# A change to a kernel

A Trainium2 kernel in Tile for eight cores. Each change is traced through the code before it is run; then its result is given, and at the end why.

## The inputs

From the reference program:

~~~python
kernel_name = 'mk_recurrent_d1_jaxref_r2_e43003'
_drawn_inputs = setup_float32
def setup_float32(seed: int=0):
    np.random.seed(seed)
    _w = jnp.asarray
    def _L0_attn_setup():
        import jax, jax.numpy as jnp
        import numpy as np
        B, C, L = (64, 256, 2048)
        key = jax.random.key(0)
        x = jax.random.normal(key, (B, C, L), dtype=jnp.float32)
        return {'x': x}
    _L0_attn_in = _L0_attn_setup()
    def _L0_ffn_setup():
        import jax, jax.numpy as jnp
        import numpy as np
        def sparsemax(z):
            E = z.shape[-1]
            z_sorted = -jnp.sort(-z, axis=-1)
            z_cum = jnp.cumsum(z_sorted, axis=-1)
            k = jnp.arange(1, E + 1, dtype=z.dtype)
            support = 1.0 + k * z_sorted > z_cum
            k_z = jnp.sum(support, axis=-1, keepdims=True)
            tau_sum = jnp.take_along_axis(z_cum, k_z.astype(jnp.int32) - 1, axis=-1)
            tau = (tau_sum - 1.0) / k_z.astype(z.dtype)
            return jnp.maximum(z - tau, 0.0)
        key = jax.random.key(0)
        ks = jax.random.split(key, 6)
        B, S, D_IN, D_OUT, E, R = (8, 1024, 2048, 2048, 8, 16)
        x = jax.random.normal(ks[0], (B, S, D_IN), dtype=jnp.float32)
        W_base = jax.random.normal(ks[1], (D_OUT, D_IN), dtype=jnp.float32) * D_IN ** (-0.5)
        b_base = jax.random.normal(ks[2], (D_OUT,), dtype=jnp.float32) * 0.01
        W_router = jax.random.normal(ks[3], (E, D_IN), dtype=jnp.float32) * D_IN ** (-0.5)
        b_router = jnp.zeros((E,), dtype=jnp.float32)
        lora_A = jax.random.normal(ks[4], (E, D_IN, R), dtype=jnp.float32) * D_IN ** (-0.5)
        lora_B = jnp.zeros((E, R, D_OUT), dtype=jnp.float32)
        return {'x': x, 'W_base': W_base, 'b_base': b_base, 'W_router': W_router, 'b_router': b_router, 'lora_A': lora_A, 'lora_B': lora_B}
    _L0_ffn_in = _L0_ffn_setup()
    _d = {'L0_attn_x': _L0_attn_in['x'], 'L0_ffn_W_base': _L0_ffn_in['W_base'], 'L0_ffn_b_base': _L0_ffn_in['b_base'], 'L0_ffn_W_router': _L0_ffn_in['W_router'], 'L0_ffn_b_router': _L0_ffn_in['b_router'], 'L0_ffn_lora_A': _L0_ffn_in['lora_A'], 'L0_ffn_lora_B': _L0_ffn_in['lora_B']}
    _x0 = _d['L0_attn_x']
    _d['L0_attn_x'] = jax.random.normal(jax.random.fold_in(jax.random.key(0), 1), (2, 2048, 2048), dtype=_x0.dtype)
    del _x0
    return _d
def setup_float32(seed=0):
    import zlib
    import numpy as np
    out = dict(_drawn_inputs(seed))
    spreads = {'L0_ffn_b_router': (0.0, 0.658), 'L0_ffn_lora_B': (0.0, 0.1)}
    factors = {'L0_ffn_b_base': 8.0}
    for name, (base, spread) in spreads.items():
        noise = np.random.default_rng([zlib.crc32(name.encode()), seed]).standard_normal(out[name].shape)
        drawn = base * np.exp(spread * noise) if base else spread * noise
        out[name] = jnp.asarray(drawn.astype(out[name].dtype))
    for name, factor in factors.items():
        out[name] = (out[name] * factor).astype(out[name].dtype)
    return out
def setup_inputs():
    return {k: jnp.asarray(v).astype(jnp.bfloat16) for k, v in setup_float32(0).items()}
~~~

## The kernel

This version passes the check below.

~~~python
from concourse import mybir, bass
from concourse.libnrt import PhysicalAddress, get_dma_mask_from_physical, logical_to_physical_core_id
BF = mybir.dt.bfloat16
F32 = mybir.dt.float32
ACT = mybir.ActivationFunctionType
ALU = mybir.AluOpType
AX = mybir.AxisListType
ET = mybir.EngineType
P = 128
D = 2048
KT = 16
NQ = 4
QW = 512
JW = 64
NT = 4
E = 8
R = 16
EPS = 1e-5
def input_shard_spec():
    return {"L0_attn_x": (None, ("core_a", "core_b", "hbm"), None)}
def kernel(tc, ins, outs):
    nc = tc.nc
    x_d = ins["L0_attn_x"]
    W_d = ins["L0_ffn_W_base"]
    b_d = ins["L0_ffn_b_base"]
    Wr_d = ins["L0_ffn_W_router"]
    br_d = ins["L0_ffn_b_router"]
    A_d = ins["L0_ffn_lora_A"]
    B_d = ins["L0_ffn_lora_B"]
    out = outs[0]
    out_v = out.rearrange("n (r ct p) (q c) -> n ct q p r c", r=8, ct=2, q=NQ)
    groups = [list(range(8))]
    pid = nc.scalar.partition_id()
    with (
        tc.sbuf_pool(name="const", bufs=1) as cp,
        tc.sbuf_pool(name="big", bufs=1) as big,
        tc.sbuf_pool(name="work", bufs=2) as wk,
        tc.sbuf_pool(name="small", bufs=1) as sm,
        tc.psum_pool(name="pt", bufs=2) as pt_pool,
        tc.psum_pool(name="ph", bufs=1) as ph_pool,
        tc.psum_pool(name="pg", bufs=1) as pg_pool,
        tc.psum_pool(name="pm", bufs=4) as pm_pool,
        tc.tile_pool(name="dram", bufs=1, space=bass.MemoryType.DRAM) as dp,
    ):
        w_nat = [big.tile([P, D], BF, name=f"w_nat{h}") for h in range(2)]
        x_sb = [big.tile([P, D], BF, name=f"x{t}") for t in range(NT)]
        for h in range(2):
            if h == 1:
                break
            for qq in range(2):
                q = h * 2 + qq
                nc.scalar.dma_start(
                    out=w_nat[h][qq * JW:(qq + 1) * JW, :],
                    in_=W_d[bass.ds(pid * JW + q * QW, JW), :],
                )
        for t in range(NT):
            n, ct = divmod(t, 2)
            nc.sync.dma_start(out=x_sb[t][:], in_=x_d[n, ct * P:(ct + 1) * P, :])
        for qq in range(2):
            q = 2 + qq
            nc.scalar.dma_start(
                out=w_nat[1][qq * JW:(qq + 1) * JW, :],
                in_=W_d[bass.ds(pid * JW + q * QW, JW), :],
            )
        a_nat = big.tile([P, E, KT, R], BF, name="a_nat")
        nc.sync.dma_start(out=a_nat[:], in_=A_d.rearrange("e (p k) r -> p e k r", p=P))
        r_nat = sm.tile([P, E, KT], BF, name="r_nat")
        nc.sync.dma_start(out=r_nat[:], in_=Wr_d.rearrange("e (p k) -> p e k", p=P))
        br_bc = sm.tile([P, E], BF, name="br_bc")
        nc.sync.dma_start(out=br_bc[:], in_=br_d[:].unsqueeze(0).broadcast_to([P, E]))
        B_sb = cp.tile([P, D], BF, name="B_sb")
        nc.sync.dma_start(out=B_sb[:], in_=B_d.rearrange("e r o -> (e r) o"))
        b_bc = cp.tile([P, D], BF, name="b_bc")
        nc.sync.dma_start(out=b_bc[:], in_=b_d[:].unsqueeze(0).broadcast_to([P, D]))
        idf = cp.tile([P, P], F32, name="idf")
        nc.gpsimd.memset(idf[:], 1.0)
        nc.gpsimd.affine_select(
            out=idf[:], in_=idf[:], pattern=[[-1, P]], base=0, channel_multiplier=1,
            compare_op=ALU.is_equal, fill=0.0,
        )
        idb = cp.tile([P, P], BF, name="idb")
        nc.gpsimd.tensor_copy(out=idb[:], in_=idf[:])
        ones1 = sm.tile([P, 1], BF, name="ones1")
        nc.gpsimd.memset(ones1[:], 1.0)
        nhalf = sm.tile([P, 1], F32, name="nhalf")
        nc.gpsimd.memset(nhalf[:], -0.5)
        smask = sm.tile([P, NT, E], F32, name="smask")
        nc.gpsimd.memset(smask[:], 1.0)
        nc.gpsimd.memset(smask[:, :, 0:1], 0.0)
        invk = sm.tile([P, NT, E], F32, name="invk")
        for e in range(E):
            nc.gpsimd.memset(invk[:, :, e:e + 1], 1.0 / (e + 1))
        acomb = cp.tile([P, KT, E * R + E], BF, name="acomb")
        nc.gpsimd.tensor_copy(
            out=acomb[:, :, 0:E * R].rearrange("p k (e r) -> p k e r", e=E),
            in_=a_nat[:].rearrange("p e k r -> p k e r"),
        )
        nc.gpsimd.tensor_copy(
            out=acomb[:, :, E * R:], in_=r_nat[:].rearrange("p e k -> p k e"),
        )
        wsend = [big.tile([P, 2, KT, JW], BF, name=f"wsend{h}") for h in range(2)]
        wT = [big.tile([P, 8, KT, JW], BF, name=f"wT{q}") for q in range(NQ)]
        gT = sm.tile([KT, 2, P], F32, name="gT")
        gall = sm.tile([KT, 8, 2, P], F32, name="gall")
        rdr = [dp.tile([7, P, QW], BF, name=f"rdr{i}") for i in range(NQ * NT)]
        def w_transpose(h):
            src = w_nat[h][:].rearrange("p (d k) -> p k d", k=KT)
            for half in range(2):
                ps = pt_pool.tile([P, 8, P], BF, name="pt")
                for kk in range(8):
                    nc.tensor.transpose(ps[:, kk, :], src[:, half * 8 + kk, :], idb[:])
                dst = wsend[h][:, :, half * 8:(half + 1) * 8, :].rearrange("p q k j -> p k q j")
                srcp = ps[:].rearrange("p k (q j) -> p k q j", q=2)
                if half == 0:
                    nc.vector.tensor_copy(out=dst, in_=srcp)
                else:
                    nc.scalar.copy(out=dst, in_=srcp)
        xn = [big.tile([P, D], BF, name=f"xn{t}") for t in range(NT)]
        xT = big.tile([P, KT, NT * P], BF, name="xT")
        def stats(t):
            mv = sm.tile([P, 2], F32, name=f"mv{t}")
            rstd = sm.tile([P, 1], F32, name=f"rstd{t}")
            if t % 2 == 0:
                st = sm.tile([P, 4, 6], F32, name=f"st{t}")
                for c in range(4):
                    nc.vector.bn_stats(out=st[:, c, :], in_=x_sb[t][:, c * 512:(c + 1) * 512])
                nc.vector.bn_aggr(out=mv[:], in_=st[:].rearrange("p a b -> p (a b)"))
                nc.vector.tensor_scalar(out=rstd[:], in0=mv[:, 1:2], scalar1=EPS, scalar2=None, op0=ALU.add)
            else:
                junk = wk.tile([P, D], BF, name="junk", bufs=1)
                sums = sm.tile([P, 2], F32, name=f"sums{t}")
                negm = sm.tile([P, 1], F32, name=f"negm{t}")
                nc.scalar.activation(junk[:], x_sb[t][:], ACT.Copy, accum_out=sums[:, 0:1])
                nc.vector.tensor_scalar(out=mv[:, 0:1], in0=sums[:, 0:1], scalar1=1.0 / D, scalar2=None, op0=ALU.mult)
                nc.vector.tensor_scalar(out=negm[:], in0=sums[:, 0:1], scalar1=-1.0 / D, scalar2=None, op0=ALU.mult)
                nc.scalar.activation(junk[:], x_sb[t][:], ACT.Square, bias=negm[:], accum_out=sums[:, 1:2])
                nc.vector.tensor_scalar(out=rstd[:], in0=sums[:, 1:2], scalar1=1.0 / D, scalar2=EPS, op0=ALU.mult, op1=ALU.add)
            nc.gpsimd.tensor_tensor(out=rstd[:], in0=rstd[:], in1=nhalf[:], op=ALU.pow)
            nc.vector.tensor_scalar(out=xn[t][:], in0=x_sb[t][:], scalar1=mv[:, 0:1], scalar2=rstd[:], op0=ALU.subtract, op1=ALU.mult)
        def x_transpose(t):
            src = xn[t][:].rearrange("p (d k) -> p k d", k=KT)
            for half in range(2):
                ps = pt_pool.tile([P, 8, P], BF, name="pt")
                for kk in range(8):
                    nc.tensor.transpose(ps[:, kk, :], src[:, half * 8 + kk, :], idb[:])
                dst = xT[:, half * 8:(half + 1) * 8, t * P:(t + 1) * P]
                if half == 0:
                    nc.vector.tensor_copy(out=dst, in_=ps[:])
                else:
                    nc.scalar.copy(out=dst, in_=ps[:])
        h_sb = sm.tile([P, NT, E * R], F32, name="h_sb")
        z = sm.tile([P, NT, E], F32, name="z")
        def lora_a(t):
            ps = ph_pool.tile([P, E * R + E], F32, name="ph")
            for k in range(KT):
                nc.tensor.matmul(ps[:], xT[:, k, t * P:(t + 1) * P], acomb[:, k, :], start=(k == 0), stop=(k == KT - 1))
            nc.vector.tensor_copy(out=h_sb[:, t, :], in_=ps[:, 0:E * R])
            nc.vector.tensor_tensor(out=z[:, t, :], in0=ps[:, E * R:], in1=br_bc[:], op=ALU.add)
        with tc.collective(
            replica_groups=groups,
            shared_outs=[w[:] for w in wT] + [gall[:]] + [r[:] for r in rdr],
            sems=NQ + 1 + NQ * NT,
        ) as cc:
            def gather_w(q):
                inc = cc.remote_dma_broadcast_einops(
                    wT[q][:].rearrange("p r k j -> p r (k j)"),
                    wsend[q // 2][:, q % 2].rearrange("p k j -> p (k j)"),
                    remote_sem=cc.sems[q], repeat="R p f -> S p R f",
                )
                cc.wait_inc(cc.sems[q], inc, acquire=[wT[q][:]])
            w_transpose(0)
            for q in range(2):
                gather_w(q)
            for t in range(NT):
                stats(t)
            for t in range(2):
                x_transpose(t)
            w_transpose(1)
            for q in range(2, NQ):
                gather_w(q)
            for t in range(2, NT):
                x_transpose(t)
            for t in range(NT):
                lora_a(t)
            zs = sm.tile([P, NT, E], F32, name="zs")
            for t in range(NT):
                nc.vector.max(out=zs[:, t, :], in_=z[:, t, :])
            zc = sm.tile([P, NT, E], F32, name="zc")
            nc.vector.tensor_tensor_scan(
                out=zc[:].rearrange("p t e -> p (t e)"), data0=smask[:].rearrange("p t e -> p (t e)"),
                data1=zs[:].rearrange("p t e -> p (t e)"), initial=0.0, op0=ALU.mult, op1=ALU.add,
            )
            nc.vector.scalar_tensor_tensor(out=zc[:], in0=zc[:], scalar=-1.0, in1=invk[:], op0=ALU.add, op1=ALU.mult)
            tau = sm.tile([P, NT], F32, name="tau")
            nc.vector.tensor_reduce(out=tau[:], in_=zc[:], axis=AX.X, op=ALU.max)
            wgt = sm.tile([P, NT, E], F32, name="wgt")
            nc.vector.tensor_tensor(out=wgt[:], in0=z[:], in1=tau[:].unsqueeze(2).broadcast_to([P, NT, E]), op=ALU.subtract)
            nc.vector.tensor_scalar(out=wgt[:], in0=wgt[:], scalar1=0.0, scalar2=None, op0=ALU.max)
            hw = sm.tile([P, NT, E * R], BF, name="hw")
            nc.vector.tensor_tensor(
                out=hw[:].rearrange("p t (e r) -> p (t e) r", e=E),
                in0=h_sb[:].rearrange("p t (e r) -> p (t e) r", e=E),
                in1=wgt[:].rearrange("p t e -> p (t e)").unsqueeze(2).broadcast_to([P, NT * E, R]),
                op=ALU.mult,
            )
            hwT = cp.tile([P, NT, P], BF, name="hwT")
            psh = pt_pool.tile([P, 8, P], BF, name="pt")
            for t in range(NT):
                nc.tensor.transpose(psh[:, t, :], hw[:, t, :], idb[:])
            nc.vector.tensor_copy(out=hwT[:], in_=psh[:, 0:NT, :])
            Dt = [big.tile([P, D], BF, name=f"D{ct}") for ct in range(2)]
            psg = pg_pool.tile([P, 2, KT], F32, name="pg")
            prods = {}
            for ct in range(2):
                nc.vector.tensor_tensor(out=Dt[ct][:], in0=xn[2 + ct][:], in1=xn[ct][:], op=ALU.subtract)
                for n in range(2):
                    pr = big.tile([P, D], BF, name=f"prod{n}{ct}")
                    prods[n, ct] = pr
                    nc.vector.tensor_tensor(out=pr[:], in0=xn[n * 2 + ct][:], in1=Dt[ct][:], op=ALU.mult)
            def gram():
                for n in range(2):
                    for k in range(KT):
                        for ct in range(2):
                            nc.tensor.matmul(psg[:, n, k:k + 1], prods[n, ct][:, k * P:(k + 1) * P], ones1[:], start=(ct == 0), stop=(ct == 1))
                g_sb = sm.tile([P, 2, KT], F32, name="g_sb")
                nc.vector.tensor_copy(out=g_sb[:], in_=psg[:])
                psgt = pg_pool.tile([KT, 2, P], F32, name="pg")
                for n in range(2):
                    nc.tensor.transpose(psgt[:, n, :], g_sb[:, n, :], idf[:])
                nc.vector.tensor_copy(out=gT[:], in_=psgt[:])
                inc = cc.remote_dma_broadcast_einops(
                    gall[:].rearrange("k r n f -> k r (n f)"), gT[:].rearrange("k n f -> k (n f)"),
                    remote_sem=cc.sems[NQ], repeat="R p f -> S p R f",
                )
                cc.wait_inc(cc.sems[NQ], inc, acquire=[gall[:]])
                gs = sm.tile([KT, 2 * P], F32, name="gs")
                nc.vector.tensor_reduce(out=gs[:], in_=gall[:].rearrange("k r n f -> k (n f) r"), axis=AX.X, op=ALU.add)
                nc.scalar.activation(gs[:], gs[:], ACT.Tanh, scale=0.5 / (D ** 0.5))
                qv = sm.tile([KT, 2, P], BF, name="qv")
                for n in range(2):
                    nc.vector.tensor_scalar(
                        out=qv[:, n, :], in0=gs[:, n * P:(n + 1) * P], scalar1=0.5, scalar2=0.5 if n == 0 else -0.5,
                        op0=ALU.mult, op1=ALU.add,
                    )
                q_dr = dp.tile([2, D], BF, name="q_dr")
                nc.sync.dma_start(out=q_dr[:].rearrange("n (k f) -> k n f", k=KT), in_=qv[:])
                Q_bc = big.tile([P, 2, D], BF, name="Q_bc")
                nc.sync.dma_start(out=Q_bc[:], in_=q_dr[:].unsqueeze(0).broadcast_to([P, 2, D]))
                for t in range(NT):
                    n, ct = divmod(t, 2)
                    pr = prods[n, ct]
                    nc.vector.tensor_tensor(out=pr[:], in0=Q_bc[:, n, :], in1=Dt[ct][:], op=ALU.mult)
                    nc.vector.scalar_tensor_tensor(out=xn[t][:], in0=xn[t][:], scalar=2.0, in1=pr[:], op0=ALU.mult, op1=ALU.add)
            def main(q, t):
                ps = pm_pool.tile([P, QW], F32, name="pm")
                for k in range(KT):
                    nc.tensor.matmul(ps[:].rearrange("p (r j) -> p r j", r=8), xT[:, k, t * P:(t + 1) * P], wT[q][:, :, k, :], start=(k == 0), stop=False)
                nc.tensor.matmul(ps[:], hwT[:, t, :], B_sb[:, q * QW:(q + 1) * QW], start=False, stop=True)
                f = wk.tile([P, QW], F32, name="f")
                nc.vector.tensor_tensor(out=f[:], in0=ps[:], in1=b_bc[:, q * QW:(q + 1) * QW], op=ALU.add)
                g = wk.tile([P, QW], BF, name="g")
                nc.scalar.activation(g[:], f[:], ACT.Silu)
                return g
            def finish(q, t, g):
                n, ct = divmod(t, 2)
                o = wk.tile([P, QW], BF, name="o", bufs=4)
                nc.vector.tensor_tensor(out=o[:], in0=g[:], in1=xn[t][:, q * QW:(q + 1) * QW], op=ALU.mult)
                nc.vector.tensor_tensor(out=o[:], in0=o[:], in1=x_sb[t][:, q * QW:(q + 1) * QW], op=ALU.add)
                i = q * NT + t
                sem = cc.sems[NQ + 1 + i]
                for arm in tc.SwitchCoreId([ET.Pool, ET.SP], n=128):
                    r = arm.logical % 8
                    root = PhysicalAddress.from_phys(logical_to_physical_core_id(arm.logical - r, arm.node_id_4))
                    if r:
                        mask = get_dma_mask_from_physical(arm.pa.phys, root.phys)
                        low, c = 0, 0
                        for bit in range(16):
                            if mask >> bit & 1 and c < 8:
                                low |= 1 << bit
                                c += 1
                        cc.remote_dma(rdr[i][r - 1], o[:], remote_sem=sem, pid=root.pnc, routing_id=root.rid, dma_engine_mask=low)
                    else:
                        nc.sync.dma_start(out=out_v[n, ct, q, :, 0, :], in_=o[:])
                        cc.wait_inc(sem, 7 * 8, acquire=[rdr[i][:]])
                        nc.sync.dma_start(out=out_v[n, ct, q, :, 1:8, :], in_=rdr[i][:].rearrange("r p c -> p r c"))
            pend = [main(0, 0)]
            gram()
            finish(0, 0, pend[0])
            for q in range(NQ):
                for t in range(NT):
                    if (q, t) != (0, 0):
                        finish(q, t, main(q, t))
~~~

## The check

Each version is built for the chip and then run in the instruction-level simulator with its race detector on. The run must end, and the outputs must be finite and agree with the reference within bounds. A version can fail by a data race, a semaphore race, a deadlock, NaN or inf, wrong values, a read of memory that it has not written, or a refusal by the build. The simulator fills memory that was never written with NaN and refuses most reads of bytes that still belong to an earlier tile. Tile gives a tile its slot at its first write; tiles of one tag take their slots in the order in which the code first writes them, while other ready work may be reordered; a deadlock over slots is found when the kernel is built.

## Change 1, to the kernel above

~~~diff
--- before.py
+++ after.py
@@ -2,6 +2,7 @@
 from concourse.libnrt import PhysicalAddress, get_dma_mask_from_physical, logical_to_physical_core_id
 BF = mybir.dt.bfloat16
 F32 = mybir.dt.float32
+I32 = mybir.dt.int32
 ACT = mybir.ActivationFunctionType
 ALU = mybir.AluOpType
 AX = mybir.AxisListType
@@ -30,11 +31,11 @@
     out = outs[0]
     out_v = out.rearrange("n (r ct p) (q c) -> n ct q p r c", r=8, ct=2, q=NQ)
     groups = [list(range(8))]
-    pid = nc.scalar.partition_id()
+    pid = nc.sync.partition_id()
     with (
         tc.sbuf_pool(name="const", bufs=1) as cp,
         tc.sbuf_pool(name="big", bufs=1) as big,
-        tc.sbuf_pool(name="work", bufs=2) as wk,
+        tc.sbuf_pool(name="work", bufs=4) as wk,
         tc.sbuf_pool(name="small", bufs=1) as sm,
         tc.psum_pool(name="pt", bufs=2) as pt_pool,
         tc.psum_pool(name="ph", bufs=1) as ph_pool,
@@ -42,32 +43,33 @@
         tc.psum_pool(name="pm", bufs=4) as pm_pool,
         tc.tile_pool(name="dram", bufs=1, space=bass.MemoryType.DRAM) as dp,
     ):
-        w_nat = [big.tile([P, D], BF, name=f"w_nat{h}") for h in range(2)]
+        def tmp4(name):
+            return wk.tile([P, D], BF, name="tmp4", bufs=6)
+        ORDER = [0, 2, 1, 3]
+        w_nat = [tmp4(f"w_nat{h}") for h in range(2)]
         x_sb = [big.tile([P, D], BF, name=f"x{t}") for t in range(NT)]
-        for h in range(2):
-            if h == 1:
-                break
-            for qq in range(2):
-                q = h * 2 + qq
-                nc.scalar.dma_start(
-                    out=w_nat[h][qq * JW:(qq + 1) * JW, :],
-                    in_=W_d[bass.ds(pid * JW + q * QW, JW), :],
-                )
-        for t in range(NT):
+        def load_x(t):
             n, ct = divmod(t, 2)
             nc.sync.dma_start(out=x_sb[t][:], in_=x_d[n, ct * P:(ct + 1) * P, :])
-        for qq in range(2):
-            q = 2 + qq
-            nc.scalar.dma_start(
-                out=w_nat[1][qq * JW:(qq + 1) * JW, :],
+        def load_w(q):
+            nc.sync.dma_start(
+                out=w_nat[q // 2][(q % 2) * JW:(q % 2 + 1) * JW, :],
                 in_=W_d[bass.ds(pid * JW + q * QW, JW), :],
             )
-        a_nat = big.tile([P, E, KT, R], BF, name="a_nat")
-        nc.sync.dma_start(out=a_nat[:], in_=A_d.rearrange("e (p k) r -> p e k r", p=P))
+        load_x(0)
+        load_w(0)
+        load_w(1)
+        load_x(2)
+        load_x(1)
+        load_x(3)
+        a_nat = tmp4("a_nat")[:].rearrange("p (e k r) -> p e k r", e=E, k=KT)
+        nc.sync.dma_start(out=a_nat, in_=A_d.rearrange("e (p k) r -> p e k r", p=P))
         r_nat = sm.tile([P, E, KT], BF, name="r_nat")
         nc.sync.dma_start(out=r_nat[:], in_=Wr_d.rearrange("e (p k) -> p e k", p=P))
         br_bc = sm.tile([P, E], BF, name="br_bc")
         nc.sync.dma_start(out=br_bc[:], in_=br_d[:].unsqueeze(0).broadcast_to([P, E]))
+        load_w(2)
+        load_w(3)
         B_sb = cp.tile([P, D], BF, name="B_sb")
         nc.sync.dma_start(out=B_sb[:], in_=B_d.rearrange("e r o -> (e r) o"))
         b_bc = cp.tile([P, D], BF, name="b_bc")
@@ -79,30 +81,25 @@
             compare_op=ALU.is_equal, fill=0.0,
         )
         idb = cp.tile([P, P], BF, name="idb")
-        nc.gpsimd.tensor_copy(out=idb[:], in_=idf[:])
+        nc.vector.tensor_copy(out=idb[:], in_=idf[:])
         ones1 = sm.tile([P, 1], BF, name="ones1")
-        nc.gpsimd.memset(ones1[:], 1.0)
-        nhalf = sm.tile([P, 1], F32, name="nhalf")
-        nc.gpsimd.memset(nhalf[:], -0.5)
+        nc.vector.memset(ones1[:], 1.0)
         smask = sm.tile([P, NT, E], F32, name="smask")
-        nc.gpsimd.memset(smask[:], 1.0)
-        nc.gpsimd.memset(smask[:, :, 0:1], 0.0)
+        nc.vector.memset(smask[:], 1.0)
+        nc.vector.memset(smask[:, :, 0:1], 0.0)
         invk = sm.tile([P, NT, E], F32, name="invk")
         for e in range(E):
-            nc.gpsimd.memset(invk[:, :, e:e + 1], 1.0 / (e + 1))
-        acomb = cp.tile([P, KT, E * R + E], BF, name="acomb")
-        nc.gpsimd.tensor_copy(
-            out=acomb[:, :, 0:E * R].rearrange("p k (e r) -> p k e r", e=E),
-            in_=a_nat[:].rearrange("p e k r -> p k e r"),
-        )
-        nc.gpsimd.tensor_copy(
-            out=acomb[:, :, E * R:], in_=r_nat[:].rearrange("p e k -> p k e"),
-        )
+            nc.vector.memset(invk[:, :, e:e + 1], 1.0 / (e + 1))
+        warm = sm.tile([P, 1], F32, name="warm")
+        nc.vector.memset(warm[:], 0.0)
+        nc.scalar.activation(warm[:], warm[:], ACT.Silu)
         wsend = [big.tile([P, 2, KT, JW], BF, name=f"wsend{h}") for h in range(2)]
         wT = [big.tile([P, 8, KT, JW], BF, name=f"wT{q}") for q in range(NQ)]
         gT = sm.tile([KT, 2, P], F32, name="gT")
         gall = sm.tile([KT, 8, 2, P], F32, name="gall")
-        rdr = [dp.tile([7, P, QW], BF, name=f"rdr{i}") for i in range(NQ * NT)]
+        NSB = 2
+        rdr = [dp.tile([7, P, QW], BF, name=f"rdr{i}") for i in range(NQ * NT - NSB)]
+        rsb = [big.tile([P, 7, QW], BF, name=f"rsb{i}") for i in range(NSB)]
         def w_transpose(h):
             src = w_nat[h][:].rearrange("p (d k) -> p k d", k=KT)
             for half in range(2):
@@ -112,31 +109,43 @@
                 dst = wsend[h][:, :, half * 8:(half + 1) * 8, :].rearrange("p q k j -> p k q j")
                 srcp = ps[:].rearrange("p k (q j) -> p k q j", q=2)
                 if half == 0:
-                    nc.vector.tensor_copy(out=dst, in_=srcp)
+                    nc.vector.tensor_scalar(out=dst, in0=srcp, scalar1=0.5, scalar2=None, op0=ALU.mult)
                 else:
-                    nc.scalar.copy(out=dst, in_=srcp)
+                    nc.scalar.mul(dst, srcp, 0.5)
         xn = [big.tile([P, D], BF, name=f"xn{t}") for t in range(NT)]
         xT = big.tile([P, KT, NT * P], BF, name="xT")
         def stats(t):
             mv = sm.tile([P, 2], F32, name=f"mv{t}")
-            rstd = sm.tile([P, 1], F32, name=f"rstd{t}")
+            v = sm.tile([P, 1], F32, name=f"v{t}")
             if t % 2 == 0:
                 st = sm.tile([P, 4, 6], F32, name=f"st{t}")
                 for c in range(4):
                     nc.vector.bn_stats(out=st[:, c, :], in_=x_sb[t][:, c * 512:(c + 1) * 512])
                 nc.vector.bn_aggr(out=mv[:], in_=st[:].rearrange("p a b -> p (a b)"))
-                nc.vector.tensor_scalar(out=rstd[:], in0=mv[:, 1:2], scalar1=EPS, scalar2=None, op0=ALU.add)
+                mean = mv[:, 0:1]
+                nc.vector.tensor_scalar(out=v[:], in0=mv[:, 1:2], scalar1=EPS, scalar2=None, op0=ALU.add)
             else:
-                junk = wk.tile([P, D], BF, name="junk", bufs=1)
+                junk = xn[t]
                 sums = sm.tile([P, 2], F32, name=f"sums{t}")
                 negm = sm.tile([P, 1], F32, name=f"negm{t}")
                 nc.scalar.activation(junk[:], x_sb[t][:], ACT.Copy, accum_out=sums[:, 0:1])
-                nc.vector.tensor_scalar(out=mv[:, 0:1], in0=sums[:, 0:1], scalar1=1.0 / D, scalar2=None, op0=ALU.mult)
-                nc.vector.tensor_scalar(out=negm[:], in0=sums[:, 0:1], scalar1=-1.0 / D, scalar2=None, op0=ALU.mult)
+                nc.scalar.mul(negm[:], sums[:, 0:1], -1.0 / D)
                 nc.scalar.activation(junk[:], x_sb[t][:], ACT.Square, bias=negm[:], accum_out=sums[:, 1:2])
-                nc.vector.tensor_scalar(out=rstd[:], in0=sums[:, 1:2], scalar1=1.0 / D, scalar2=EPS, op0=ALU.mult, op1=ALU.add)
-            nc.gpsimd.tensor_tensor(out=rstd[:], in0=rstd[:], in1=nhalf[:], op=ALU.pow)
-            nc.vector.tensor_scalar(out=xn[t][:], in0=x_sb[t][:], scalar1=mv[:, 0:1], scalar2=rstd[:], op0=ALU.subtract, op1=ALU.mult)
+                nc.vector.tensor_scalar(out=mv[:, 0:1], in0=negm[:], scalar1=-1.0, scalar2=None, op0=ALU.mult)
+                mean = mv[:, 0:1]
+                nc.vector.tensor_scalar(out=v[:], in0=sums[:, 1:2], scalar1=1.0 / D, scalar2=EPS, op0=ALU.mult, op1=ALU.add)
+            nh = sm.tile([P, 1], F32, name=f"nh{t}")
+            nc.vector.tensor_scalar(out=nh[:], in0=v[:], scalar1=-0.5, scalar2=None, op0=ALU.mult)
+            sh = sm.tile([P, 1], I32, name=f"sh{t}")
+            nc.vector.tensor_scalar(out=sh[:], in0=v[:].bitcast(I32), scalar1=1, scalar2=None, op0=ALU.logical_shift_right)
+            y = sm.tile([P, 1], F32, name=f"y{t}")
+            nc.vector.tensor_scalar(out=y[:].bitcast(I32), in0=sh[:], scalar1=-1.0, scalar2=float(0x5f3759df), op0=ALU.mult, op1=ALU.add)
+            u = sm.tile([P, 1], F32, name=f"u{t}")
+            for it in range(3):
+                nc.vector.tensor_scalar(out=u[:], in0=y[:], scalar1=y[:], scalar2=nh[:], op0=ALU.mult, op1=ALU.mult)
+                nc.vector.tensor_scalar(out=y[:], in0=u[:], scalar1=1.5, scalar2=y[:], op0=ALU.add, op1=ALU.mult)
+            nc.vector.tensor_scalar(out=y[:], in0=y[:], scalar1=2.0, scalar2=None, op0=ALU.mult)
+            nc.vector.tensor_scalar(out=xn[t][:], in0=x_sb[t][:], scalar1=mean, scalar2=y[:], op0=ALU.subtract, op1=ALU.mult)
         def x_transpose(t):
             src = xn[t][:].rearrange("p (d k) -> p k d", k=KT)
             for half in range(2):
@@ -150,15 +159,18 @@
                     nc.scalar.copy(out=dst, in_=ps[:])
         h_sb = sm.tile([P, NT, E * R], F32, name="h_sb")
         z = sm.tile([P, NT, E], F32, name="z")
+        acomb = cp.tile([P, KT, E * R + E], BF, name="acomb")
         def lora_a(t):
             ps = ph_pool.tile([P, E * R + E], F32, name="ph")
             for k in range(KT):
                 nc.tensor.matmul(ps[:], xT[:, k, t * P:(t + 1) * P], acomb[:, k, :], start=(k == 0), stop=(k == KT - 1))
             nc.vector.tensor_copy(out=h_sb[:, t, :], in_=ps[:, 0:E * R])
             nc.vector.tensor_tensor(out=z[:, t, :], in0=ps[:, E * R:], in1=br_bc[:], op=ALU.add)
+        def last_on(engine):
+            return next(i for i in reversed(nc.cur_bb.bb.instructions) if i.engine == engine)
         with tc.collective(
             replica_groups=groups,
-            shared_outs=[w[:] for w in wT] + [gall[:]] + [r[:] for r in rdr],
+            shared_outs=[w[:] for w in wT] + [gall[:]] + [r[:] for r in rdr] + [r[:] for r in rsb],
             sems=NQ + 1 + NQ * NT,
         ) as cc:
             def gather_w(q):
@@ -171,16 +183,42 @@
             w_transpose(0)
             for q in range(2):
                 gather_w(q)
-            for t in range(NT):
+            for t in ORDER:
                 stats(t)
-            for t in range(2):
                 x_transpose(t)
-            w_transpose(1)
-            for q in range(2, NQ):
-                gather_w(q)
-            for t in range(2, NT):
-                x_transpose(t)
-            for t in range(NT):
+            Dt = [big.tile([P, D], BF, name=f"D{ct}") for ct in range(2)]
+            psg = pg_pool.tile([P, 2, KT], F32, name="pg")
+            prods = {}
+            for ct in range(2):
+                nc.vector.tensor_tensor(out=Dt[ct][:], in0=xn[2 + ct][:], in1=xn[ct][:], op=ALU.subtract)
+                for n in range(2):
+                    pr = tmp4(f"prod{n}{ct}")
+                    prods[n, ct] = pr
+                    nc.vector.tensor_tensor(out=pr[:], in0=xn[n * 2 + ct][:], in1=Dt[ct][:], op=ALU.mult)
+            for n in range(2):
+                for k in range(KT):
+                    for ct in range(2):
+                        nc.tensor.matmul(psg[:, n, k:k + 1], prods[n, ct][:, k * P:(k + 1) * P], ones1[:], start=(ct == 0), stop=(ct == 1))
+            g_sb = sm.tile([P, 2, KT], F32, name="g_sb")
+            nc.vector.tensor_copy(out=g_sb[:], in_=psg[:])
+            psgt = pg_pool.tile([KT, 2, P], F32, name="pg")
+            for n in range(2):
+                nc.tensor.transpose(psgt[:, n, :], g_sb[:, n, :], idf[:])
+            nc.vector.tensor_copy(out=gT[:], in_=psgt[:])
+            inc = cc.remote_dma_broadcast_einops(
+                gall[:].rearrange("k r n f -> k r (n f)"), gT[:].rearrange("k n f -> k (n f)"),
+                remote_sem=cc.sems[NQ], repeat="R p f -> S p R f",
+            )
+            g_ins = last_on(ET.Pool)
+            cc.wait_inc(cc.sems[NQ], inc, acquire=[gall[:]])
+            nc.vector.tensor_scalar(
+                out=acomb[:, :, 0:E * R].rearrange("p k (e r) -> p k e r", e=E),
+                in0=a_nat.rearrange("p e k r -> p k e r"), scalar1=0.5, scalar2=None, op0=ALU.mult,
+            )
+            nc.vector.tensor_scalar(
+                out=acomb[:, :, E * R:], in0=r_nat[:].rearrange("p e k -> p k e"), scalar1=0.5, scalar2=None, op0=ALU.mult,
+            )
+            for t in ORDER:
                 lora_a(t)
             zs = sm.tile([P, NT, E], F32, name="zs")
             for t in range(NT):
@@ -208,65 +246,34 @@
             for t in range(NT):
                 nc.tensor.transpose(psh[:, t, :], hw[:, t, :], idb[:])
             nc.vector.tensor_copy(out=hwT[:], in_=psh[:, 0:NT, :])
-            Dt = [big.tile([P, D], BF, name=f"D{ct}") for ct in range(2)]
-            psg = pg_pool.tile([P, 2, KT], F32, name="pg")
-            prods = {}
-            for ct in range(2):
-                nc.vector.tensor_tensor(out=Dt[ct][:], in0=xn[2 + ct][:], in1=xn[ct][:], op=ALU.subtract)
-                for n in range(2):
-                    pr = big.tile([P, D], BF, name=f"prod{n}{ct}")
-                    prods[n, ct] = pr
-                    nc.vector.tensor_tensor(out=pr[:], in0=xn[n * 2 + ct][:], in1=Dt[ct][:], op=ALU.mult)
-            def gram():
-                for n in range(2):
-                    for k in range(KT):
-                        for ct in range(2):
-                            nc.tensor.matmul(psg[:, n, k:k + 1], prods[n, ct][:, k * P:(k + 1) * P], ones1[:], start=(ct == 0), stop=(ct == 1))
-                g_sb = sm.tile([P, 2, KT], F32, name="g_sb")
-                nc.vector.tensor_copy(out=g_sb[:], in_=psg[:])
-                psgt = pg_pool.tile([KT, 2, P], F32, name="pg")
-                for n in range(2):
-                    nc.tensor.transpose(psgt[:, n, :], g_sb[:, n, :], idf[:])
-                nc.vector.tensor_copy(out=gT[:], in_=psgt[:])
-                inc = cc.remote_dma_broadcast_einops(
-                    gall[:].rearrange("k r n f -> k r (n f)"), gT[:].rearrange("k n f -> k (n f)"),
-                    remote_sem=cc.sems[NQ], repeat="R p f -> S p R f",
-                )
-                cc.wait_inc(cc.sems[NQ], inc, acquire=[gall[:]])
-                gs = sm.tile([KT, 2 * P], F32, name="gs")
-                nc.vector.tensor_reduce(out=gs[:], in_=gall[:].rearrange("k r n f -> k (n f) r"), axis=AX.X, op=ALU.add)
-                nc.scalar.activation(gs[:], gs[:], ACT.Tanh, scale=0.5 / (D ** 0.5))
-                qv = sm.tile([KT, 2, P], BF, name="qv")
-                for n in range(2):
-                    nc.vector.tensor_scalar(
-                        out=qv[:, n, :], in0=gs[:, n * P:(n + 1) * P], scalar1=0.5, scalar2=0.5 if n == 0 else -0.5,
-                        op0=ALU.mult, op1=ALU.add,
-                    )
-                q_dr = dp.tile([2, D], BF, name="q_dr")
-                nc.sync.dma_start(out=q_dr[:].rearrange("n (k f) -> k n f", k=KT), in_=qv[:])
-                Q_bc = big.tile([P, 2, D], BF, name="Q_bc")
-                nc.sync.dma_start(out=Q_bc[:], in_=q_dr[:].unsqueeze(0).broadcast_to([P, 2, D]))
-                for t in range(NT):
-                    n, ct = divmod(t, 2)
-                    pr = prods[n, ct]
-                    nc.vector.tensor_tensor(out=pr[:], in0=Q_bc[:, n, :], in1=Dt[ct][:], op=ALU.mult)
-                    nc.vector.scalar_tensor_tensor(out=xn[t][:], in0=xn[t][:], scalar=2.0, in1=pr[:], op0=ALU.mult, op1=ALU.add)
+            w_transpose(1)
+            with tc.issue_after(g_ins):
+                for q in range(2, NQ):
+                    gather_w(q)
             def main(q, t):
                 ps = pm_pool.tile([P, QW], F32, name="pm")
                 for k in range(KT):
                     nc.tensor.matmul(ps[:].rearrange("p (r j) -> p r j", r=8), xT[:, k, t * P:(t + 1) * P], wT[q][:, :, k, :], start=(k == 0), stop=False)
                 nc.tensor.matmul(ps[:], hwT[:, t, :], B_sb[:, q * QW:(q + 1) * QW], start=False, stop=True)
-                f = wk.tile([P, QW], F32, name="f")
+                f = wk.tile([P, QW], F32, name="f", bufs=3)
                 nc.vector.tensor_tensor(out=f[:], in0=ps[:], in1=b_bc[:, q * QW:(q + 1) * QW], op=ALU.add)
-                g = wk.tile([P, QW], BF, name="g")
+                g = wk.tile([P, QW], BF, name="g", bufs=6)
                 nc.scalar.activation(g[:], f[:], ACT.Silu)
                 return g
+            def make_s(q):
+                cs = slice(q * QW, (q + 1) * QW)
+                for t in ORDER:
+                    n, ct = divmod(t, 2)
+                    pr = wk.tile([P, QW], BF, name="pr", bufs=2)
+                    nc.vector.tensor_tensor(out=pr[:], in0=Q_bc[n][:, cs], in1=Dt[ct][:, cs], op=ALU.mult)
+                    nc.vector.tensor_tensor(out=xn[t][:, cs], in0=xn[t][:, cs], in1=pr[:], op=ALU.add)
             def finish(q, t, g):
                 n, ct = divmod(t, 2)
                 o = wk.tile([P, QW], BF, name="o", bufs=4)
                 nc.vector.tensor_tensor(out=o[:], in0=g[:], in1=xn[t][:, q * QW:(q + 1) * QW], op=ALU.mult)
                 nc.vector.tensor_tensor(out=o[:], in0=o[:], in1=x_sb[t][:, q * QW:(q + 1) * QW], op=ALU.add)
-                i = q * NT + t
+                i = q * NT + ORDER.index(t)
+                in_sb = i - (NQ * NT - NSB)
                 sem = cc.sems[NQ + 1 + i]
                 for arm in tc.SwitchCoreId([ET.Pool, ET.SP], n=128):
                     r = arm.logical % 8
@@ -278,15 +285,35 @@
                             if mask >> bit & 1 and c < 8:
                                 low |= 1 << bit
                                 c += 1
-                        cc.remote_dma(rdr[i][r - 1], o[:], remote_sem=sem, pid=root.pnc, routing_id=root.rid, dma_engine_mask=low)
+                        dst = rdr[i][r - 1] if in_sb < 0 else rsb[in_sb][:, r - 1, :]
+                        cc.remote_dma(dst, o[:], remote_sem=sem, pid=root.pnc, routing_id=root.rid, dma_engine_mask=low)
                     else:
                         nc.sync.dma_start(out=out_v[n, ct, q, :, 0, :], in_=o[:])
-                        cc.wait_inc(sem, 7 * 8, acquire=[rdr[i][:]])
-                        nc.sync.dma_start(out=out_v[n, ct, q, :, 1:8, :], in_=rdr[i][:].rearrange("r p c -> p r c"))
-            pend = [main(0, 0)]
-            gram()
-            finish(0, 0, pend[0])
-            for q in range(NQ):
-                for t in range(NT):
-                    if (q, t) != (0, 0):
-                        finish(q, t, main(q, t))
+                        dst = rdr[i] if in_sb < 0 else rsb[in_sb]
+                        src = rdr[i][:].rearrange("r p c -> p r c") if in_sb < 0 else dst[:]
+                        cc.wait_inc(sem, 7 * 8, acquire=[dst[:]])
+                        nc.sync.dma_start(out=out_v[n, ct, q, :, 1:8, :], in_=src)
+            pend = [main(0, t) for t in ORDER]
+            gs = sm.tile([KT, 2 * P], F32, name="gs")
+            nc.vector.tensor_reduce(out=gs[:], in_=gall[:].rearrange("k r n f -> k (n f) r"), axis=AX.X, op=ALU.add)
+            nc.scalar.activation(gs[:], gs[:], ACT.Tanh, scale=0.125 / (D ** 0.5))
+            qv = sm.tile([KT, 2, P], BF, name="qv")
+            for n in range(2):
+                nc.vector.tensor_scalar(
+                    out=qv[:, n, :], in0=gs[:, n * P:(n + 1) * P], scalar1=0.25, scalar2=0.25 if n == 0 else -0.25,
+                    op0=ALU.mult, op1=ALU.add,
+                )
+            q_dr = dp.tile([2, D], BF, name="q_dr")
+            nc.sync.dma_start(out=q_dr[:].rearrange("n (k f) -> k n f", k=KT), in_=qv[:])
+            Q_bc = [tmp4(f"Q{n}") for n in range(2)]
+            for n in range(2):
+                nc.sync.dma_start(out=Q_bc[n][:], in_=q_dr[n].unsqueeze(0).broadcast_to([P, D]))
+            make_s(0)
+            for t, g in zip(ORDER, pend):
+                finish(0, t, g)
+            for q in range(1, NQ):
+                for j, t in enumerate(ORDER):
+                    g = main(q, t)
+                    if j == 0:
+                        make_s(q)
+                    finish(q, t, g)
~~~

### Trace

1. The hunks, in order.
 - `I32` is added. `pid` moves to the sync queue, and the `work` pool default goes to 4.
 - `tmp4`, a tag of `[P, D]` BF with `bufs=6`, takes over w_nat, a_nat, the prods and Q_bc. The loads are reordered on sync.
 - Constants move from gpsimd to vector. `nhalf` goes and `warm` comes. acomb is built later.
 - `rdr` shrinks to 14 DRAM tiles, and two SBUF tiles `rsb` of `[P, 7, QW]` appear.
 - w is scaled by 0.5. `stats` uses an integer seed and three Newton steps, and the odd-t junk lands in xn[t].
 - `rsb` joins shared_outs, and the gram work moves before `lora_a`.
 - w_transpose(1) and the gathers of q 2 and 3 move later, the gathers under `issue_after`.
 - f gets 3 bufs, g 6, pr 2. `make_s` and the reordered `finish` close the kernel.

2. Tag `tmp4`, in order of first write: `load_w(0)` writes w_nat0, then a_nat, then w_nat1 through `load_w(2)`, then prod00, prod10, prod01, prod11, then Q0 and Q1. That is nine tiles over six slots. The first six need no release.
 - prod11 needs one release. w_nat0 is last read by w_transpose(0), which is earlier in the code and depends only on the load and idb.
 - Q0 and Q1 come after the acomb build (last read of a_nat), the gram matmuls (a read of all prods) and w_transpose(1).
 No cycle appears: each release precedes its claimant in the code.

3. Is the scaling consistent? y is doubled, so xn = 2x̂, while W and acomb carry 0.5, so main and the router keep their values. Dt is 2D and prods are 4 times the old ones, so the gram is 4 times larger; `scale=0.125 / (D ** 0.5)` is a quarter of 0.5. qv is half the old value: half of Q times 2D gives Q·D, added to xn = 2x̂, where the old code had `scalar=2.0`. The values agree.

4. Is the rsqrt sound? The seed is `0x5f3759df - (bits >> 1)`. The Trainium skill says raw-bit shifts are exact on the 32-bit lane, and the subtraction in fp32 only rounds the seed. u = y·y·(-v/2) and y = (u+1.5)·y is Newton's step, run three times, which removes the seed's rounding. In each instruction the two scalars are either an immediate and a pointer or two F32 pointers. All of this is legal.

5. Does junk in xn[t] damage anything? The two ScalarE activations write xn[1] or xn[3] whole, then the last `tensor_scalar` overwrites it whole, and x_transpose reads it afterwards. For t = 1, `negm` is -mean, and mv is its negation. Both are written before they are read.

6. PSUM: pt 2, ph 1, pg 1 and pm 4 banks make 8. psg is evacuated to g_sb before psgt is first written in the one pg slot. Each gram column closes (ct 0, then ct 1) before the next column's start, so no open group is cleared. Four pending mains use four pm slots, and each is freed by its add into f. g holds four pending tiles of six slots.

7. Receive buffers: `i = q * NT + ORDER.index(t)` runs 0 to 15. For i = 0, in_sb = -14 and rdr[0] is used; at i = 13, rdr[13] is the last DRAM tile; i = 14 and 15 use rsb[0] and rsb[1]. Seven senders fill r - 1 = 0 to 6 of `[:, r - 1, :]`, and the root waits 7·8 = 56 on that i's own semaphore with `acquire=[dst[:]]`. This closes.

8. `issue_after(g_ins)` puts the gathers of q 2 and 3 behind the last Pool instruction of the gT broadcast. Each core sends gT before it waits for gall, so no ring of cores forms in the printed lines. The internals of the collective are left out.

9. SBUF space. f, g, pr, rsb and tmp4 all change size, so bytes per partition are summed. The Trainium skill gives trn2 224 KiB less a 16 KiB scratch, about 208 KiB = 212,992 bytes.
 - Before, big: w_nat 8192, x 16384, a_nat 4096, wsend 8192, wT 65536, xn 16384, xT 16384, Dt 8192, prods 16384, Q_bc 8192 = 167,936.
 - Before, const: B_sb 4096, b_bc 4096, idf 512, idb 256, acomb 4352, hwT 1024 = 14,336.
 - Before, work: junk 4096, f 4096, g 2048, o 4096 = 14,336.
 - Before, small: gall 8192, h_sb 2048, gT, gs and hw 1024 each, qv 512, r_nat 256, and smask, invk, z, zs, zc, wgt and g_sb at 128 each = 14,976, plus about 704 for the tiny tiles at 32-byte rounding = 15,680.
 - Before, total: 212,288, which fits with 704 bytes to spare.

10. The same sum after the change.
 - big: x 16384, wsend 8192, wT 65536, rsb 2·7168 = 14336, xn 16384, xT 16384, Dt 8192 = 145,408.
 - const: 14,336, unchanged.
 - work: tmp4 6·4096 = 24576, f 3·2048 = 6144, g 6·1024 = 6144, o 4096, pr 2048 = 43,008.
 - small: 15,680, with nhalf traded for warm and v for rstd, plus nh, sh, y and u for four t at 32 each (512) = 16,192.
 - total: 218,944, which is 5,952 bytes over 212,992.

11. Can the excess be an artefact? Dropping every tiny tile and all rounding from small still leaves 145,408 + 14,336 + 43,008 + 14,976 = 217,728, over by 4,736. All four SBUF pools are open together in one `with`, and every tile other than those tagged tmp4, f, g, o and pr has its own name and so its own slot. Sharing saved the separate w_nat, a_nat, prods and Q_bc (36,864) and junk (4096), 40,960 in all. It spent 24,576 on tmp4, 14,336 on rsb, 2048 on f, 4096 on g and 2048 on pr, 47,104. The net growth is 6,144 before the small pool, against 704 bytes of room.

12. Weighing: dataflow, slot order, semaphores and scaling close on the printed lines. The space sum does not close, and it would be met when pools are placed, before any instruction runs. The remaining doubt is the exact usable size, given as about 208 KiB. The forecast is a refusal for lack of SBUF.

Verdict before the run: the build refuses it (chance of passing: 13 in 100).

### Result

The version was refused by the build.

~~~text
ValueError: Not enough space for pool "small" with 15.8125 kb per partition, max_allocated=0 in MemoryType.SB. There was 9.84375 kb per partition left
Pool allocated at kernel.py:47
~~~

## Trying a fix

Steps 9 to 11 found it. The message's pool "small" wants 15.8125 kb, step 10's 16,192 bytes, with 9.84375 kb, 10,080 bytes, left: 6,112 short. One `rsb` tile holds 7,168 bytes, so `NSB = 1` suffices while the other slot counts stay.

~~~diff
--- before.py
+++ after.py
@@ -98,5 +98,5 @@
         gT = sm.tile([KT, 2, P], F32, name="gT")
         gall = sm.tile([KT, 8, 2, P], F32, name="gall")
-        NSB = 2
+        NSB = 1
         rdr = [dp.tile([7, P, QW], BF, name=f"rdr{i}") for i in range(NQ * NT - NSB)]
         rsb = [big.tile([P, 7, QW], BF, name=f"rsb{i}") for i in range(NSB)]
~~~

The pool "small" gets 10,080 + 7,168 = 17,248 bytes against 16,192, so 1,056 remain. `rdr` grows to 15 tiles, i = 14 goes to rdr[14] and i = 15 to rsb[0], and the 21 semaphores and the count of 56 are unchanged. The space sum is safe; what may still hide is a fault in the integer seed of `stats`, the `tmp4` slot order, or the ordering of the late gathers. Chance of passing: 84 in 100.

The patched version passed the check.

The run confirms the shortfall and that one `rsb` tile covers it, and shows no second fault; the patched version was not run on a chip. The patch cures the fault and adds no wait. It gives up one of the change's two SBUF receive buffers: i = 14 lands in DRAM again. Room could also be sought in `gall`, 8,192 bytes wide on 16 partitions.

## Why change 1 failed

All four SBUF pools of the one `with` are open together, so their sum per partition has to fit, and the pool that no longer fits is the one named. A tile takes its free size on every partition, however few it uses. The limit of about 208 KiB is from the Trainium skill's page on SBUF; the printed 15.8125 kb for "small" is reached only with `gall` counted at its full 8,192 bytes. Before the change the same sum, 212,288 bytes, fitted with 544 to spare.

On a chip. The build refuses this version, so no program exists and nothing reaches a chip.

The trace in hindsight. The forecast of a refusal was right, and by the true cause. Steps 9 to 11 decided it.

False: step 9, "fits with 704 bytes to spare". The message implies 202,752 + 10,080 = 212,832 usable, so 544; step 11's "704 bytes of room" repeats it. Step 10, "5,952 bytes over" is 6,112, and step 11's "over by 4,736" is 4,896.

Step 4, "an immediate and a pointer or two F32 pointers": the seed line has two immediates, `scalar1=-1.0` and `scalar2=float(0x5f3759df)`, and so has the line that writes `v` for odd t, `scalar1=1.0 / D, scalar2=EPS`. Two immediates are legal as well, so the step's conclusion stands.

The result settles step 12's doubt about the usable size. The patched version passed, so the space was the one fault that the check found.

To carry over. When a change trades private tiles for a shared tag and adds receive buffers or deeper `bufs` in a nearly full SBUF, add up all open pools in bytes per partition. A tile on few partitions, such as `gall` with 16, still costs its full free size on every one.
